# A change to a kernel

A Trainium2 kernel in raw Bass. Each change is traced through the code before it is run; then its result is given, and at the end why.

## The inputs

From the reference program:

~~~python
kernel_name = 'mk_gnn_ffn_d2_gnn_r8_a59c07'
~~~

The reference program's inputs, by name, type and shape:

~~~text
x: float32 [6250, 256]
src: int32 [206250]
dst: int32 [206250]
L0_gnn_W: float32 [256, 256]
L0_gnn_b: float32 [256]
L0_gnn_gamma: float32 [256]
L0_gnn_beta: float32 [256]
L0_ffn_router_w: float32 [8, 256]
L0_ffn_w1: float32 [8, 256, 256]
L0_ffn_b1: float32 [8, 256]
L0_ffn_w2: float32 [8, 256, 256]
L0_ffn_b2: float32 [8, 256]
L1_gnn_W: float32 [256, 256]
L1_gnn_a_src: float32 [4, 64]
L1_gnn_a_dst: float32 [4, 64]
L1_gnn_bias_gat: float32 [256]
L1_gnn_W_res: float32 [256, 256]
L1_gnn_b_res: float32 [256]
L1_gnn_gamma: float32 [256]
L1_gnn_beta: float32 [256]
L1_ffn_gate_w: float32 [256, 8]
L1_ffn_gate_b: float32 [8]
L1_ffn_w1: float32 [8, 256, 1024]
L1_ffn_b1: float32 [8, 1024]
L1_ffn_w2: float32 [8, 1024, 256]
L1_ffn_b2: float32 [8, 256]
~~~

## The kernel

This version passes the check below. Parts that the changes do not touch are left out, as marked.

~~~python
from contextlib import ExitStack
import concourse.bass as bass
from concourse import mybir
ALU = mybir.AluOpType
ACT = mybir.ActivationFunctionType
AX_X = mybir.AxisListType.X
F32 = mybir.dt.float32
BF16 = mybir.dt.bfloat16
I32 = mybir.dt.int32
U32 = mybir.dt.uint32
P = 128
NODES = 6250
D = 256
KC = D // P
NB = -(-NODES // P)
TAIL = NODES - (NB - 1) * P
EDGES = 206250
T = 2
GROUP = T * P
NG = -(-EDGES // GROUP)
# ... lines 21 to 23 left out
PAD_DST = 8191
STEPS = NG + NB - 1
W = 16
SPW = W // T
NW = -(-STEPS // SPW)
STEPS4 = NW * SPW
SQ = -(-STEPS4 // P)
BANK = 512
H = 4
C = D // H
HW_ = C + 1
RW = H * HW_
RA = RW + H
WH = W * H
MASK = 3 * P + 2
LN_EPS = 1e-5
E = 8
NEG = -1.0e38
# ... lines 42 to 46 left out
        self.eng, self.sem, self.base = eng, sem, 0
        self.i, self.per, self.k = 0, None, 0
    def begin(self, i=0, per=None):
        assert self.k == 0
        self.i, self.per, self.k = i, per, 0
    def link(self, ins):
        self.k += 1
        ins.then_inc(self.sem, 1)
        self.eng.wait_ge(self.sem, self.i * (self.per or 0) + (self.base + self.k))
# ... lines 56 to 64 left out
    def mark(self, ins):
        self.note(ins)
        return self.k
    def need(self, k):
        self.eng.wait_ge(self.sem, self.i * (self.per or 0) + (self.base + k))
# ... lines 70 to 75 left out
def at_least(eng, sem, n):
    if not isinstance(n, int) or n > 0:
        eng.wait_ge(sem, n)
def starts_of(nc, eng, g, first, count, n):
    row = g["rank_of_step"][0:1, n, bass.ds(first, count)]
    scale = (RA, 3 * H)[n]
    _, values = nc.values_load_multi_w_load_instructions(
        row, engines=[eng.engine], min_val=0, max_val=(NB - 1) * scale,
        skip_runtime_bounds_check_because="a rank of at most NB - 1, times the width of one")
    return values
def rows_of(nc, eng, g, i, count, n):
    _, values = nc.values_load_multi_w_load_instructions(
        g["block_of_rank"][0:1, n, bass.ds(i, count)], engines=[eng.engine], min_val=0, max_val=(NB - 1) * (P, D)[n],
        skip_runtime_bounds_check_because="a block number of at most NB - 1, times the width of one")
    return values
def row_of(nc, eng, g, i):
    return rows_of(nc, eng, g, i, 1, 0)[0]
def tile_at(t, i, width):
    return t[:, bass.ds(i * width, width)]
# ... lines 95 to 100 left out
def memory(nc, ctx, phase, spent=None):
    def sb(name, shape, dt=F32):
        return ctx.enter_context(nc.sbuf_tensor(f"{phase}_{name}", shape, dt))
    def ps(name, width):
        return ctx.enter_context(nc.psum_tensor(f"{phase}_{name}", [P, 512], F32))[:, 0:width]
    def sem(name):
        made = ctx.enter_context(nc.semaphore(f"{phase}_{name}"))
        if spent is not None:
            spent.append(made)
        return made
    return sb, ps, sem
def start_phase(nc, a, g):
    with ExitStack() as ctx:
# ... lines 114 to 120 stand in the diff
        pidx_i = sb("pidx_i", [P, 1], I32)
        pidx = sb("pidx", [P, 1])
        spos_i = sb("spos_i", [P, SQ], I32)
        spos = sb("spos", [P, SQ])
# ... lines 125 to 130 left out
        far = sb("far", [P, 1])
        earlier = sb("earlier", [P, P])
        step_back = sb("step_back", [P, P])
        corner = sb("corner", [P, P])
        groups_in = sb("groups_in", [P, 1])
        ends_at = sb("ends_at", [P, NB])
        groups_before = sb("groups_before", [P, 1])
        visits = sb("visits", [P, 1])
        key = sb("key", [P, 1])
        spread = sb("spread", [P, 2, NB])
        ahead_of = sb("ahead_of", [P, 2, NB])
        rank = sb("rank", [P, 1])
        begin = sb("begin", [P, 1])
        finish = sb("finish", [P, 1])
        block_group = sb("block_group", [P, 2])
        at_rank = sb("at_rank", [P, NB])
        pidx_wide = sb("pidx_wide", [P, P])
        within = sb("within", [P, SQ * P])
        blk = sb("blk", [P, SQ])
        block_at = sb("block_at", [NB, 1])
        grp = sb("grp", [P, SQ])
# ... lines 152 to 163 stand in the diff
        work = [sb(f"work{k}", [P, 3, GROUP]) for k in range(2)]
        masks = sb("masks", [P, SQ * T, MASK], BF16)
        drow = sb("drow", [P, SQ, GROUP], BF16)
        ends = sb("ends", [P, 2, SQ * T])
        span = sb("span", [NW, 2, W + 2])
        step_flags = sb("step_flags", [NW, 4, W])
        head_flags = sb("head_flags", [NW, 4, H, W])
        zero_row = sb("zero_row", [1, 2])
        stats = sb("stats", [P, NB, 6])
        mean = sb("mean", [P, NB])
        var = sb("var", [P, NB])
        half = sb("half", [P, NB])
        offset = sb("offset", [P, NB])
        w_in = sb("w_in", [P, KC, D])
# ... lines 178 to 184 stand in the diff
        DEEP = 6
        parts = [sb(f"parts{k}", [P, 3, D], BF16) for k in range(DEEP)]
        step_ps = [ps(f"step_ps{k}", 512)[0:1, :] for k in range(2)]
        small_ps = ps("small_ps", 512)
        blk_ps = small_ps[:, 0:2 * SQ].rearrange("p (q n) -> p q n", n=2)
        groups_ps = small_ps[:, 28:29]
        below_ps = small_ps[:, 30:31]
        block_at_ps = small_ps[0:NB, 31:32]
        spread_ps = small_ps[:, 32:32 + 2 * NB].rearrange("p (n b) -> p n b", n=2)
        perm_ps = small_ps[:, 130:130 + NB]
        ends_ps = small_ps[:, 180:180 + NB]
        total_ps = small_ps[:, 230:230 + NB]
# ... lines 197 to 203 stand in the diff
        own = sem("own")
        iotas = sem("iotas")
# ... lines 206 to 208 left out
        x_in = [sem(f"x_in{k}") for k in range(SETS)]
        consts = sem("consts")
# ... lines 211 to 215 left out
        within_ready = sem("within_ready")
        blocks_counted = sem("blocks_counted")
        groups_known = sem("groups_known")
        blocks_known = sem("blocks_known")
        reach_known = sem("reach_known")
        edges_in, *deg_in = g["row_fetches"]
        deg_used = sem("deg_used")
# ... lines 223 to 226 left out
        masks_out = sem("masks_out")
        span_in = sem("span_in")
        flags_ready = sem("flags_ready")
# ... lines 230 to 234 left out
        xn_ready = sem("xn_ready")
        xn_turned = sem("xn_turned")
# ... lines 237 to 247 stand in the diff
            return [slice(c, min(c + BANK, n)) for c in range(0, n, BANK)]
        @block.gpsimd
        def _(pool):
            nc.gpsimd.iota(pidx_i[:, :], [[1, 1]], base=0, channel_multiplier=1).then_inc(iotas, 1)
# ... lines 252 to 271 stand in the diff
            with nc.allow_non_contiguous_dma(reason="the last destination of each group"):
# ... lines 273 to 306 stand in the diff
        @block.vector
        def _(dve):
            v = nc.vector
            ch = Chain(dve, own)
            v.memset(last_i[:, SQ - 1:SQ], PAD_DST).then_inc(pads_ready, 1)
            v.memset(zero_row[:, :], 0.0)
            v.memset(masks[:, :, 0:1], NEG)
# ... lines 314 to 320 stand in the diff
            ch.link(v.tensor_copy(iota_f[:, :], iota_i))
            v.tensor_scalar(g["upper"][:, :], iota_f[:, 0:P], pidx[:, 0:1], None, ALU.is_ge).then_inc(consts, 1)
# ... lines 323 to 330 left out
            v.tensor_scalar(g["ident"][:, :], iota_f[:, 0:P], pidx[:, 0:1], None, ALU.is_equal).then_inc(consts, 1)
# ... lines 332 to 343 left out
            v.tensor_scalar(spread[:, 0, :], g["ident"][:, 0:NB], key[:, 0:1], None, ALU.mult)
            v.tensor_scalar(spread[:, 1, :], g["ident"][:, 0:NB], visits[:, 0:1], None, ALU.mult).then_inc(keys_ready, 1)
            v.tensor_copy(spos[:, :], spos_i[:, :])
            dve.wait_ge(keys_spread, 1)
# ... lines 348 to 389 stand in the diff
                ch.note(v.tensor_tensor(mean[:, c], stats[:, c, 1], stats[:, c, 4], ALU.add))
                ch.note(v.tensor_tensor(half[:, c], stats[:, c, 1], stats[:, c, 4], ALU.subtract))
                ch.link(v.tensor_tensor(var[:, c], stats[:, c, 2], stats[:, c, 5], ALU.add))
                ch.note(v.tensor_scalar(mean[:, c], mean[:, c], 0.5, None, ALU.mult))
                ch.link(v.scalar_tensor_tensor(half[:, c], half[:, c], 0.25, half[:, c], ALU.mult, ALU.mult))
                v.scalar_tensor_tensor(var[:, c], var[:, c], 1.0 / D, half[:, c], ALU.mult, ALU.add).then_inc(var_ready, 1)
            def set_scales(m):
                c = slice(m * SET, (m + 1) * SET)
                dve.wait_ge(root_ready, m + 1)
                ch.link(v.reciprocal(var[:, c], var[:, c]))
                v.scalar_tensor_tensor(offset[:, c], mean[:, c], -1.0, var[:, c], ALU.mult, ALU.mult).then_inc(scales_ready, 1)
            def edge_work(q):
                at_least(dve, edges_turned, 3 * (q - 1))
                ds_, nx_ = dst_s[:, q, 0:GROUP], dst_s[:, q, 1:GROUP + 1]
                v.tensor_copy(work[q % 2][:, 0, :], src_s[:, q, :])
                ch.link(v.tensor_scalar(work[q % 2][:, 1, :], ds_, blk[:, q:q + 1], None, ALU.subtract))
                v.tensor_tensor(work[q % 2][:, 2, :], ds_, nx_, ALU.not_equal).then_inc(work_ready, 1)
                v.tensor_scalar(drow[:, q, :], work[q % 2][:, 1, :], -1.0, float(P), ALU.max, ALU.min)
            def tile_masks():
                for q in range(SQ):
                    d3 = dst_s[:, q, 0:GROUP].rearrange("p (t e) -> p t e", t=T)
                    m = masks[:, q * T:(q + 1) * T, :]
                    v.tensor_copy(ends[:, 0, q * T:(q + 1) * T], d3[:, :, 0])
                    v.tensor_copy(ends[:, 1, q * T:(q + 1) * T], d3[:, :, P - 1])
                    v.tensor_tensor(m[:, :, 1:P], d3[:, :, 1:P], d3[:, :, 0:P - 1], ALU.not_equal)
                    v.tensor_tensor(m[:, :, P + 2:2 * P + 2], d3, d3[:, :, 0:1].broadcast_to([P, T, P]), ALU.not_equal)
                    v.tensor_tensor(m[:, :, 2 * P + 2:3 * P + 2], d3, d3[:, :, P - 1:P].broadcast_to([P, T, P]), ALU.not_equal)
                dve.drain()
                v.tensor_scalar(masks[:, :, 1:P], masks[:, :, 1:P], NEG, None, ALU.mult)
                v.tensor_scalar(masks[:, :, P + 2:3 * P + 2], masks[:, :, P + 2:3 * P + 2], NEG, None, ALU.mult).then_inc(masks_ready, 1)
            def count_set(m):
                dve.wait_ge(deg_in[m % 2], 16 * SET * (m // 2 + 1))
                for i in range(SET):
# ... lines 423 to 478 stand in the diff
            def take_root(m):
                c = slice(m * SET, (m + 1) * SET)
                act.wait_ge(var_ready, m + 1)
                s.activation(var[:, c], var[:, c], ACT.Sqrt, bias=g["eps"][:, 0:1]).then_inc(root_ready, 1)
            def keep_edges(n):
                q, arr = divmod(n, 3)
                act.wait_ge(edges_turned, n + 1)
                out = g["edges"][arr][:, q * P * T:(q + 1) * P * T].rearrange("e (s t) -> e t s", t=T)
                s.copy(out, edge_ps[:, :, :]).then_inc(edges_kept, 1)
            def norm(i):
                if i % SET == 0:
                    act.wait_ge(scales_ready, i // SET + 1)
# ... lines 491 to 493 left out
            def move(i):
                act.wait_ge(xn_turned, i + 1)
                at_least(act, rows_ready, i - 1)
# ... lines 497 to 531 stand in the diff
            pe.wait_ge(hot_ready, 1)
            pe.wait_ge(consts, 2)
# ... lines 534 to 539 left out
            pe.wait_ge(consts, 3)
# ... lines 541 to 550 left out
            pe.wait_ge(within_ready, 1)
            for q in range(SQ):
# ... lines 553 to 558 stand in the diff
            def turn(i):
# ... lines 560 to 564 left out
            def rows(i):
# ... lines 566 to 570 left out
            def turn_edges(n):
                q, arr = divmod(n, 3)
                pe.wait_ge(work_ready, q + 1)
                at_least(pe, edges_kept, n)
# ... lines 575 to 598 stand in the diff
        v.bn_stats(stats[:, bass.ds(i * 6, 6)], xf[:, bass.ds(i * pitch, D)])
    st = stats[:, :].rearrange("p (b s) -> p b s", s=6)
    dve.drain()
# ... lines 602 to 607 left out
def flow_phase(nc, a, g):
    with ExitStack() as ctx:
        sb, ps, sem = memory(nc, ctx, "flow")
        RING = 14
# ... lines 612 to 620 left out
        index = g["edges"][0]
        rows = [sb(f"rows{k}", [P, T, 3 * D], BF16) for k in range(RING)]
# ... lines 623 to 639 left out
        xn = sb("xn", [P, D])
# ... lines 641 to 647 left out
        rest = sb("rest", [P, E])
# ... lines 649 to 666 left out
        left = sb("left", [P, NB, H])
# ... lines 668 to 686 left out
        rows_out = [sem(f"rows_out{k}") for k in range(2)]
# ... lines 688 to 734 left out
        def _(sp):
# ... lines 736 to 754 left out
            def load(n, c):
                k = (c + PER) % PER
                at = row_of(nc, sp, g, n)
                if has(n, PER):
                    sp.wait_ge(x_out[k % 2], (n - k % 2) * 8 - 16)
                sp.dma_start(x_blk[k][:, :], a["x"][bass.ds(at, P), :]).then_inc(x_loaded[k], 16)
            def store(b, c):
                k = (c + PER) % PER
                at = row_of(nc, sp, g, b)
                sp.wait_ge(rows_ready, b + 1)
                sp.dma_start(g["table1"][bass.ds(at, P), :], row[k % 2][:, :]).then_inc(rows_out[k % 2], 16)
                sp.wait_ge(res_ready, b + 1)
                sp.dma_start(g["x_mid"][bass.ds(at, P), :], x_blk[k][:, :]).then_inc(x_out[k % 2], 16)
                sp.dma_start(g["residual"][bass.ds(at, P), :], res[k % 2][:, :]).then_inc(rows_out[k % 2], 16)
# ... lines 769 to 795 left out
                v.tensor_scalar(down[:, :], g["iota"][:, 0:E], -1.0, float(E), ALU.mult, ALU.add)
# ... lines 797 to 819 left out
                ch.link(v.scalar_tensor_tensor(node[:, :], tile_at(g["acc"], n, RA)[:, 0:D], g["dinv"][:, bass.ds(n, 1)],
                                               bias[:, :], ALU.mult, ALU.add))
# ... lines 822 to 938 left out
            v.tensor_copy(iota_ps[:, :], g["iota"][:, :])
# ... lines 940 to 1128 left out
def gat_steps_phase(nc, a, g):
    with ExitStack() as ctx:
        sb, ps, sem = memory(nc, ctx, "gat_steps")
        RING = 4
# ... lines 1133 to 1137 left out
        index = g["edges"][0]
        rows = [sb(f"rows{k}", [P, W, RA]) for k in range(RING)]
        onehot = [sb(f"onehot{k}", [P, W, P]) for k in range(2)]
        onehot_t = sb("onehot_t", [P, W * P], BF16)
        drow = [sb(f"drow{k}", [P, W * P], BF16) for k in range(2)]
        mask = [sb(f"mask{k}", [WH, MASK], BF16) for k in range(2)]
        flags = [sb(f"flags{k}", [1, 4, H, W]) for k in range(2)]
# ... lines 1145 to 1168 left out
        far = [sb(f"far{n}", [P, H]) for n in range(2)]
# ... lines 1170 to 1265 left out
            def load(w, k):
                at_least(sp, max_ready, w - 1)
                for h in range(H):
                    sp.dma_start(mask[k][h * W:(h + 1) * W, :], g["masks"][bass.ds(w * W, W), :]).then_inc(flags_in[k], 16)
                sp.dma_start(flags[k][:, :, :, :].rearrange("one n h t -> one (n h t)"), g["flags"][bass.ds(w, 1), :]
                             ).then_inc(flags_in[k], 16)
                at_least(sp, onehot_t_ready, w - 1)
                sp.dma_start(drow[k][:, :], g["drow"].rearrange("s e -> (s e)")[bass.ds(w * (W * P), W * P)].partition_broadcast(P)
                             ).then_inc(flags_in[k], 16)
# ... lines 1275 to 1279 left out
            def store(k):
                at = row_of(nc, sp, g, k)
                sp.wait_ge(normed[1], k + 1)
                sp.dma_start(g["ends_x"][bass.ds(at, P), 0:D], x_new[:, :]).then_inc(stored, 16)
                sp.dma_start(g["ends_x"][bass.ds(at, P), D:2 * D], tile_at(g["acc"], k, RA)[:, 0:D]).then_inc(stored, 16)
# ... lines 1285 to 1472 left out
            v.tensor_copy(iota_ps[:, 0:P], g["iota"][:, :])
            v.tensor_copy(iota_ps[:, P:P + 1], g["pidx"][:, :])
# ... lines 1475 to 1483 left out
            ch.note(v.tensor_scalar(absent[:, :], g["dinv"][:, :], 0.9, -1.0e30, ALU.is_ge, ALU.mult))
# ... lines 1485 to 1522 left out
                acc = headed_one(tile_at(g["acc"], k, RA)[:, 0:RW])
# ... lines 1524 to 1533 left out
                src, out = ((node[:, :], node[:, :]), (x_new[:, :], tile_at(g["acc"], k, RA)[:, 0:D]))[n]
# ... lines 1535 to 1631 left out
                    ins = t.transpose(xt_ps[:, c, :], tile_at(g["acc"], k, RA)[:, c * P:(c + 1) * P], g["ident"][:, :])
# ... lines 1633 to 1678 left out
def expert_phase(nc, a, g, out):
    with ExitStack() as ctx:
        sb, ps, sem = memory(nc, ctx, "expert")
        NT = -(-CAP // P)
# ... lines 1683 to 1697 left out
        before = sb("before", [P, NB, E])
        one = sb("one", [P, NB])
# ... lines 1700 to 1704 left out
        index = sb("index", [P, NB], I32)
# ... lines 1706 to 1766 left out
            def load(e):
                k = e % 2
                at_least(sp, down_ready, (e - 1) * NT)
                sp.dma_start(w1[k][:, :, :], a["L1_ffn_w1"][e * D:(e + 1) * D, :].rearrange("(c p) f -> p c f", p=P)
                             ).then_inc(weights_in[k], 16)
                sp.dma_start(w2[k][:, :, :], a["L1_ffn_w2"][e * F:(e + 1) * F, :].rearrange("(c p) d -> p c d", p=P)
                             ).then_inc(weights_in[k], 16)
# ... lines 1774 to 1817 left out
                v.tensor_scalar(down[:, :], g["iota"][:, 0:E], -1.0, float(E), ALU.mult, ALU.add)
                v.tensor_scalar(lane[:, :], g["iota"][:, 0:E], float(PITCH), None, ALU.mult)
# ... lines 1820 to 1836 left out
                v.tensor_tensor(ahead[:, :, :], g["later"][:, :].unsqueeze(2).broadcast_to([NB, NB, E]),
                                totals[:, :].unsqueeze(1).broadcast_to([NB, NB, E]), ALU.mult).then_inc(ahead_ready, 1)
# ... lines 1839 to 1853 left out
                ch.link(v.tensor_tensor(in_cell[:, b, :], g["iota"][:, 0:CELLS].unsqueeze(1).broadcast_to([P, CHUNK, CELLS]),
                                        cell[:, 1, b].unsqueeze(2).broadcast_to([P, CHUNK, CELLS]), ALU.is_equal))
                v.tensor_tensor(at_lane[:, b, :], g["iota"][:, :].unsqueeze(1).broadcast_to([P, CHUNK, P]),
                                cell[:, 0, b].unsqueeze(2).broadcast_to([P, CHUNK, P]), ALU.is_equal)
# ... lines 1858 to 1991 left out
def program(nc, a, out):
    with ExitStack() as whole:
        def sb(name, shape, dt=F32, ctx=whole):
            return ctx.enter_context(nc.sbuf_tensor(name, shape, dt))
        g = {"table0": nc.dram_tensor("table0", [NB * P, 3 * D], BF16).ap(),
             "table1": nc.dram_tensor("table1", [NB * P, RW], F32).ap(),
             "residual": nc.dram_tensor("residual", [NB * P, D], F32).ap(),
             "x_mid": nc.dram_tensor("x_mid", [NB * P, D], F32).ap(),
             "masks": nc.dram_tensor("masks", [SQ * P * T, MASK], BF16).ap(),
             "drow": nc.dram_tensor("drow", [SQ * P, GROUP], BF16).ap(),
             "ends": nc.dram_tensor("ends", [2, 1 + SQ * P * T], F32).ap(),
             "flags": nc.dram_tensor("flags", [NW, 4 * H * W], F32).ap(),
             "ends_x": nc.dram_tensor("ends_x", [NB * P, 2 * D], F32).ap(),
             "iota": sb("iota", [P, P]), "pidx": sb("pidx", [P, 1]),
             "ident": sb("ident", [P, P]),
# ... lines 2007 to 2014 left out
            g["rank_of_step"] = sb("rank_of_step", [1, 2, SQ * P], I32, graph)
            g["block_of_rank"] = sb("block_of_rank", [1, 2, NB], I32, graph)
            g["name"] = sb("name", [P, NB], F32, graph)
            g["later"] = sb("later", [NB, NB], F32, graph)
            g["dinv"] = sb("dinv", [P, NB], F32, graph)
# ... lines 2020 to 2023 left out
                g["acc"] = sb("acc", [P, NB * RA], F32, graph)
# ... lines 2025 to 2055 left out
            aps["dst_rows"] = nc.dram_tensor("in_dst_rows", rows.shape, mybir.dt.from_np(rows.dtype), kind="ExternalInput").ap()
# ... lines 2057 to 2064 left out
~~~

## The check

Each version is built for the chip and then run in the instruction-level simulator with its race detector on. The run must end, and the outputs must be finite and agree with the reference within bounds. A version can fail by a data race, a semaphore race, a deadlock, NaN or inf, wrong values, a read of memory that it has not written, or a refusal by the build. The simulator fills memory that was never written with NaN and refuses most reads of bytes that still belong to an earlier tile. The race detector takes semaphore waits and drains, with what follows from them, as order. Queue order serves between TensorE's matmuls and transposes, except in the row-tile case below; on another engine it does not order a compute instruction's write after an earlier compute instruction's read, whatever the distance. It also counts as data races, when nothing orders them, two engines on one PSUM bank and 32-partition quadrant, reads included; two matmuls from different row tiles of one tiling mode into one bank and quadrant; and two Pool instructions in which different Q7 cores both read or both write the same 16 partitions, the cores being counted from each operand's start partition. A wait on an engine's compute instruction covers its earlier compute instructions. Most reads of SBUF or PSUM bytes last written under another tensor's name are refused, padding included.

## Change 1, to the kernel above

~~~diff
--- before.py
+++ after.py
@@ -114,7 +114,9 @@
         sb, ps, sem = memory(nc, ctx, "start", g["spent"])
         SET = 7
         SETS = NB // SET
-        EDGES_AT = (1, 3, 5)
+        EDGES_AT = (2, 4, 6)
+        LAG = 3 * SET
+        FIRST = 2
         LAST = NGP - (SQ - 1) * P
         assert SETS * SET == NB and EDGES % GROUP and 0 < LAST <= P
         iota_f = sb("iota_f", [P, SQ * P])
@@ -152,12 +154,13 @@
         grp_i = sb("grp_i", [P, SQ], I32)
         total = sb("total", [P, NB])
         upto = sb("upto", [P, NB])
-        reach = sb("reach", [P, 2, NB])
+        reach = sb("reach", [P, 2, NB + 1])
         reach_i = sb("reach_i", [P, NB], I32)
-        reach_next = sb("reach_next", [P, 2, NB])
+        rank_of_block = sb("rank_of_block", [1, NB], I32)
         hit = sb("hit", [P, SET, GROUP], BF16)
         hot = hit[:, :, :].rearrange("p s e -> p (s e)").rearrange("p (n q e) -> p n q e", n=2, e=P)
         degree = sb("degree", [P, NB])
+        dinv_n = sb("dinv_n", [P, NB])
         dinv_t = sb("dinv_t", [NB, P])
         dst_s = sb("dst_s", [P, SQ, GROUP + 1], I32)
         src_s = sb("src_s", [P, SQ, GROUP], I32)
@@ -178,7 +181,7 @@
         w_t = sb("w_t", [P, KC, D])
         xn = [sb(f"xn{k}", [P, D]) for k in range(2)]
         xn_t = [w_in[:, k, :].rearrange("p (c n) -> p c n", c=KC) for k in range(2)]
-        left = xn
+        left = [sb(f"left{k}", [P, D]) for k in range(2)]
         with ExitStack() as counted:
             deg_rows = [counted.enter_context(nc.sbuf_tensor(f"start_deg_rows{k}", [P, SET, GROUP + 1], I32)) for k in range(2)]
         iota_i = deg_rows[0][:, :, :].rearrange("p s e -> p (s e)")[:, 0:SQ * P]
@@ -197,7 +200,8 @@
         upto_ps = small_ps[:, 280:280 + NB]
         dinv_t_ps = small_ps[0:NB, 330:330 + P]
         dinv_ps = small_ps[:, 460:460 + NB]
-        reach_ps = small_ps[:, 32:32 + 2 * NB]
+        reach_ps = [small_ps[:, 32 + 2 * SET * m:32 + 2 * SET * (m + 1)].rearrange("p (n b) -> p n b", n=2) for m in range(SETS)]
+        rank_ps = small_ps[0:1, 180:180 + NB]
         edge_ps = ps("edge_ps", T * P).rearrange("p (t e) -> p t e", t=T)
         xt_ps = [ps(f"xt_ps{k}", 512).rearrange("p (c n) -> p c n", c=KC) for k in range(2)]
         row_ps = [ps(f"row_ps{k}", D) for k in range(2)]
@@ -237,11 +241,19 @@
         xn_t_ready = sem("xn_t_ready")
         rows_ready = sem("rows_ready")
         rows_kept = sem("rows_kept")
-        reach_ready = sem("reach_ready")
-        degrees = sem("degrees")
-        dinv_ready = sem("dinv_ready")
+        set_counted = sem("set_counted")
+        steps_ready = sem("steps_ready")
+        degree_ready = sem("degree_ready")
+        degree_rooted = sem("degree_rooted")
+        dinv_known = sem("dinv_known")
+        dinv_turned = sem("dinv_turned")
+        dinv_kept = sem("dinv_kept")
+        dinv_ranked = sem("dinv_ranked")
         high_ready = sem("high_ready")
+        left_ready = sem("left_ready")
+        mid_ready = sem("mid_ready")
         parts_ready = sem("parts_ready")
+        self_ready = sem("self_ready")
         rows_out = [sem(f"rows_out{k}") for k in range(DEEP)]
         block = ctx.enter_context(nc.Block())
         def cuts(n):
@@ -252,20 +264,36 @@
             nc.gpsimd.iota(iota_i, [[1, SQ * P]], base=0, channel_multiplier=0).then_inc(iotas, 1)
             nc.gpsimd.iota(spos_i[:, :], [[P, SQ]], base=0, channel_multiplier=1).then_inc(iotas, 1)
             nc.gpsimd.iota(nid_i[:, :], [[P, NB]], base=0, channel_multiplier=1).then_inc(iotas, 1)
+            def degree_rows(m):
+                at_least(pool, deg_used, m - 1)
+                for i in range(SET):
+                    nc.gpsimd.indirect_dma_start(
+                        out=deg_rows[m % 2][:, i, :], out_offset=None, in_=a["dst_rows"][:, :],
+                        in_offset=bass.IndirectOffsetOnAxis(ap=reach_i[:, m * SET + i:m * SET + i + 1], axis=0)
+                        ).then_inc(deg_in[m % 2], 16)
+            def own_rows(m):
+                _, at = nc.values_load_multi_w_load_instructions(
+                    rank_of_block[0:1, m * SET:(m + 1) * SET], engines=[pool.engine], min_val=0, max_val=(NB - 1) * RA,
+                    skip_runtime_bounds_check_because="a rank of at most NB - 1, times the width of one")
+                pool.wait_ge(dinv_known, m + 1)
+                for i in range(m * SET, (m + 1) * SET):
+                    pool.wait_ge(rows_kept, i + 1)
+                    nc.gpsimd.tensor_tensor(g["acc"][:, bass.ds(at[i - m * SET], D)], g["x"][:, i, :],
+                                            dinv_n[:, i:i + 1].broadcast_to([P, D]), ALU.mult).then_inc(self_ready, 1)
+            pool.wait_ge(reach_known, 1)
+            degree_rows(0)
+            degree_rows(1)
             pool.wait_ge(groups_known, 1)
             for q in range(SQ):
                 for out, arr in ((dst_s[:, q, :], a["dst_rows"]), (src_s[:, q, :], a["src"])):
                     nc.gpsimd.indirect_dma_start(
                         out=out, out_offset=None, in_=arr[:, :],
                         in_offset=bass.IndirectOffsetOnAxis(ap=grp_i[:, q:q + 1], axis=0)).then_inc(edges_in, 16)
-            pool.wait_ge(reach_known, 1)
-            for b in range(NB):
-                m, i = divmod(b, SET)
-                if i == 0:
-                    at_least(pool, deg_used, m - 1)
-                nc.gpsimd.indirect_dma_start(
-                    out=deg_rows[m % 2][:, i, :], out_offset=None, in_=a["dst_rows"][:, :],
-                    in_offset=bass.IndirectOffsetOnAxis(ap=reach_i[:, b:b + 1], axis=0)).then_inc(deg_in[m % 2], 16)
+            for m in range(2, SETS):
+                degree_rows(m)
+            pool.wait_ge(blocks_known, 1)
+            for m in range(SETS):
+                own_rows(m)
         @block.sync
         def _(sp):
             sp.wait_ge(pads_ready, 1)
@@ -273,34 +301,42 @@
                 sp.dma_start(last_i[:, 0:SQ - 1], a["dst"][0:(SQ - 1) * P, GROUP - 1:GROUP].rearrange("(q p) one -> p (q one)", p=P)
                              ).then_inc(last_in, 16)
                 sp.dma_start(last_i[0:LAST, SQ - 1:SQ], a["dst"][(SQ - 1) * P:NGP, GROUP - 1:GROUP]).then_inc(last_in, 16)
+            def load(m):
+                c = slice(m * SET, (m + 1) * SET)
+                sp.dma_start(g["x"][:, c, :], a["x"].rearrange("(b p) d -> p b d", p=P)[:, c, :]).then_inc(x_in[m], 16)
+            def store(m):
+                for i in range(m * SET, (m + 1) * SET):
+                    sp.wait_ge(parts_ready, i + 1)
+                    sp.dma_start(g["table0"][i * P:(i + 1) * P, :], parts[i % DEEP][:, :, :].rearrange("p s d -> p (s d)")
+                                 ).then_inc(rows_out[i % DEEP], 16)
+            load(0)
             sp.dma_start(w_in[:, :, :], a["L0_gnn_W"].rearrange("(o p) k -> p o k", p=P)).then_inc(w_loaded, 16)
-            sp.wait_ge(blocks_known, 1)
-            for m in range(SETS):
-                for i, at in enumerate(rows_of(nc, sp, g, m * SET, SET, 0)):
-                    sp.dma_start(g["x"][:, m * SET + i, :], a["x"][bass.ds(at, P), :]).then_inc(x_in[m], 16)
+            for m in range(1, SETS):
+                load(m)
+            sp.wait_ge(consts, 1)
             with nc.allow_non_contiguous_dma(reason="the ends of each tile"):
                 for n in range(2):
                     sp.dma_start(g["ends"][n:n + 1, 0:1], zero_row[:, 0:1]).then_inc(masks_out, 16)
+                for m in range(0, SETS - 3):
+                    store(m)
                 sp.wait_ge(masks_ready, 1)
+                for n in range(2):
+                    sp.dma_start(g["ends"][n, 1:1 + SQ * P * T].rearrange("(q p t) -> p q t", p=P, t=T),
+                                 ends[:, n, :].rearrange("p (q t) -> p q t", t=T)).then_inc(masks_out, 16)
                 sp.dma_start(g["masks"].rearrange("(q p t) c -> p q t c", p=P, t=T),
                              masks[:, :, :].rearrange("p (q t) c -> p q t c", t=T)).then_inc(masks_out, 16)
                 sp.dma_start(g["drow"].rearrange("(q p) e -> p q e", p=P), drow[:, :, :]).then_inc(masks_out, 16)
-                for n in range(2):
-                    sp.dma_start(g["ends"][n, 1:1 + SQ * P * T].rearrange("(q p t) -> p q t", p=P, t=T),
-                                 ends[:, n, :].rearrange("p (q t) -> p q t", t=T)).then_inc(masks_out, 16)
+                store(SETS - 3)
                 sp.wait_ge(masks_out, 16 * 6)
                 for n in range(2):
                     row = g["ends"][n, 0:NW * W].rearrange("(w t) -> w t", t=W)
                     sp.dma_start(span[:, n, 0:W], row).then_inc(span_in, 16)
                     tail = g["ends"][n, W:W + NW * W].rearrange("(w t) -> w t", t=W)
                     sp.dma_start(span[:, n, W:W + 2], tail[:, 0:2]).then_inc(span_in, 16)
+            store(SETS - 2)
             sp.wait_ge(flags_ready, 1)
             sp.dma_start(g["flags"][:, :], head_flags[:, :, :, :].rearrange("w n h t -> w (n h t)")).then_inc(masks_out, 16)
-            for m in range(SETS):
-                for i, at in enumerate(rows_of(nc, sp, g, m * SET, SET, 0), m * SET):
-                    sp.wait_ge(parts_ready, i + 1)
-                    sp.dma_start(g["table0"][bass.ds(at, P), :], parts[i % DEEP][:, :, :].rearrange("p s d -> p (s d)")
-                                 ).then_inc(rows_out[i % DEEP], 16)
+            store(SETS - 1)
             for k in range(DEEP):
                 sp.wait_ge(rows_out[k], 16 * len(range(k, NB, DEEP)))
             sp.wait_ge(masks_out, 16 * 7)
@@ -314,7 +350,7 @@
             v.memset(masks[:, :, P:P + 2], NEG)
             v.memset(g["ones"][:, :], 1.0)
             v.memset(ones_b[:, :], 1.0)
-            v.memset(reach_next[:, :, :], 0.0)
+            v.memset(reach[:, :, 0:1], 0.0)
             v.memset(g["eps"][:, :], LN_EPS).then_inc(consts, 1)
             dve.wait_ge(iotas, 4)
             ch.link(v.tensor_copy(pidx[:, :], pidx_i[:, :]))
@@ -348,42 +384,47 @@
             v.tensor_copy(upto[:, :], upto_ps[:, :])
             v.tensor_copy(total[:, :], total_ps[:, :])
             ch.link(v.tensor_tensor(groups_before[:, :], below_ps[:, :], groups_in[:, :], ALU.subtract))
-            ch.link(v.tensor_scalar(ahead_of[:, 0, :], spread_ps[:, 0, :], key[:, 0:1], None, ALU.is_lt))
-            ch.link(v.tensor_tensor(ahead_of[:, 1, :], spread_ps[:, 1, :], ahead_of[:, 0, :], ALU.mult))
-            v.reduce_sum(rank[:, :], ahead_of[:, 0, :], AX_X)
-            ch.link(v.reduce_sum(begin[:, :], ahead_of[:, 1, :], AX_X))
-            ch.link(v.tensor_tensor(begin[:, :], begin[:, :], far[:, :], ALU.add))
-            ch.link(v.tensor_tensor(finish[:, :], begin[:, :], visits[:, :], ALU.add))
-            ch.link(v.tensor_scalar(within[:, :], iota_f[:, :], begin[:, 0:1], None, ALU.is_ge))
-            v.tensor_copy(block_group[:, 0:1], pidx[:, :])
-            v.tensor_tensor(block_group[:, 1:2], groups_before[:, :], begin[:, :], ALU.subtract)
-            v.tensor_scalar(at_rank[:, :], iota_f[:, 0:NB], rank[:, 0:1], None, ALU.is_equal)
-            ch.link(v.scalar_tensor_tensor(within[:, :], iota_f[:, :], finish[:, 0:1], within[:, :], ALU.is_lt, ALU.mult))
-            dve.sem_inc(within_ready, 1)
-            ch.link(v.tensor_tensor_scan(reach[:, 0, :], total[:, :], total[:, :], 0.0, ALU.add, ALU.bypass))
-            ch.link(v.tensor_tensor(reach[:, 0, :], reach[:, 0, :], total[:, :], ALU.subtract))
-            ch.link(v.tensor_tensor(reach[:, 0, :], reach[:, 0, :], upto[:, :], ALU.add))
-            dve.wait_ge(blocks_counted, 1)
-            v.tensor_copy(block_at[:, :], block_at_ps[:, :])
-            ch.link(v.tensor_tensor(grp[:, :], spos[:, :], blk_ps[:, :, 1], ALU.add))
-            v.tensor_scalar(grp_i[:, :], grp[:, :], float(NG), None, ALU.min).then_inc(groups_known, 1)
-            for n, scale in enumerate((P, D)):
-                ins = v.tensor_scalar(g["block_of_rank"][:, n, :], perm_ps[0:1, :], float(scale), None, ALU.mult)
-            ins.then_inc(blocks_known, 1)
-            v.tensor_copy(reach_i[:, :], reach[:, 0, :]).then_inc(reach_known, 1)
-            v.tensor_scalar(g["name"][:, :], perm_ps[:, :], float(P), pidx[:, 0:1], ALU.mult, ALU.add)
-            v.tensor_scalar(g["later"][:, :], perm_ps[0:NB, :], block_at[:, 0:1], None, ALU.is_gt)
-            ch.link(v.tensor_scalar(blk[:, :], blk_ps[:, :, 0], float(P), None, ALU.mult))
-            for k, c in enumerate(cuts(SQ * P)):
-                for n, scale in enumerate((RA, 3 * H)):
-                    v.tensor_scalar(g["rank_of_step"][:, n, c], step_ps[k][:, 0:c.stop - c.start], float(scale), None, ALU.mult)
-            v.tensor_copy(g["iota"][:, :], iota_f[:, 0:P])
-            v.tensor_copy(g["pidx"][:, :], pidx[:, :])
-            v.tensor_tensor(step_back[:, :], g["ident"][:, :], earlier[:, :], ALU.subtract)
-            v.tensor_scalar(corner[:, :], corner[:, :], -1.0, None, ALU.mult)
+            up_to = reach[:, 0, 1:NB + 1]
+            ch.link(v.tensor_tensor_scan(up_to, total[:, :], total[:, :], 0.0, ALU.add, ALU.bypass))
+            ch.link(v.tensor_tensor(up_to, up_to, total[:, :], ALU.subtract))
+            ch.link(v.tensor_tensor(up_to, up_to, upto[:, :], ALU.add))
+            v.tensor_copy(reach_i[:, :], up_to).then_inc(reach_known, 1)
+            def ranks():
+                ch.link(v.tensor_scalar(ahead_of[:, 0, :], spread_ps[:, 0, :], key[:, 0:1], None, ALU.is_lt))
+                ch.link(v.tensor_tensor(ahead_of[:, 1, :], spread_ps[:, 1, :], ahead_of[:, 0, :], ALU.mult))
+                v.reduce_sum(rank[:, :], ahead_of[:, 0, :], AX_X)
+                ch.link(v.reduce_sum(begin[:, :], ahead_of[:, 1, :], AX_X))
+                ch.link(v.tensor_tensor(begin[:, :], begin[:, :], far[:, :], ALU.add))
+                ch.link(v.tensor_tensor(finish[:, :], begin[:, :], visits[:, :], ALU.add))
+                ch.link(v.tensor_scalar(within[:, :], iota_f[:, :], begin[:, 0:1], None, ALU.is_ge))
+                v.tensor_copy(block_group[:, 0:1], pidx[:, :])
+                v.tensor_tensor(block_group[:, 1:2], groups_before[:, :], begin[:, :], ALU.subtract)
+                v.tensor_scalar(at_rank[:, :], iota_f[:, 0:NB], rank[:, 0:1], None, ALU.is_equal)
+                ch.link(v.scalar_tensor_tensor(within[:, :], iota_f[:, :], finish[:, 0:1], within[:, :], ALU.is_lt, ALU.mult))
+                dve.sem_inc(within_ready, 1)
+            def places():
+                dve.wait_ge(blocks_counted, 1)
+                ch.link(v.tensor_tensor(grp[:, :], spos[:, :], blk_ps[:, :, 1], ALU.add))
+                v.tensor_scalar(grp_i[:, :], grp[:, :], float(NG), None, ALU.min).then_inc(groups_known, 1)
+                v.tensor_scalar(blk[:, :], blk_ps[:, :, 0], float(P), None, ALU.mult)
+                v.tensor_tensor(step_back[:, :], g["ident"][:, :], earlier[:, :], ALU.subtract)
+                v.tensor_scalar(corner[:, :], corner[:, :], -1.0, None, ALU.mult)
+                v.tensor_scalar(rank_of_block[:, :], rank_ps[:, :], float(RA), None, ALU.mult).then_inc(blocks_known, 1)
+            def orders():
+                v.tensor_copy(block_at[:, :], block_at_ps[:, :])
+                for n, scale in enumerate((P, D)):
+                    v.tensor_scalar(g["block_of_rank"][:, n, :], perm_ps[0:1, :], float(scale), None, ALU.mult)
+                v.tensor_scalar(g["name"][:, :], perm_ps[:, :], float(P), pidx[:, 0:1], ALU.mult, ALU.add)
+                dve.drain()
+                v.tensor_scalar(g["later"][:, :], perm_ps[0:NB, :], block_at[:, 0:1], None, ALU.is_gt)
+                for k, c in enumerate(cuts(SQ * P)):
+                    for n, scale in enumerate((RA, 3 * H)):
+                        v.tensor_scalar(g["rank_of_step"][:, n, c], step_ps[k][:, 0:c.stop - c.start], float(scale), None, ALU.mult)
+                v.tensor_copy(g["iota"][:, :], iota_f[:, 0:P])
+                v.tensor_copy(g["pidx"][:, :], pidx[:, :])
             def set_stats(m):
                 c = slice(m * SET, (m + 1) * SET)
-                dve.wait_ge(x_in[m], 16 * SET)
+                dve.wait_ge(x_in[m], 16)
                 for b in range(m * SET, (m + 1) * SET):
                     v.bn_stats(stats[:, b, :], g["x"][:, b, :])
                 dve.drain()
@@ -423,56 +464,83 @@
                     b = m * SET + i
                     v.tensor_scalar(hit[:, i, :], deg_rows[m % 2][:, i, 0:GROUP], nid[:, b:b + 1], None, ALU.is_le)
                 dve.drain().then_inc(deg_used, 1)
-                ch.link(v.reduce_sum(reach[:, 1, m * SET:(m + 1) * SET], hit[:, :, :], AX_X))
-            def split(i):
+                v.reduce_sum(reach[:, 1, 1 + m * SET:1 + (m + 1) * SET], hit[:, :, :], AX_X).then_inc(set_counted, 1)
+            def degrees(m):
+                c = slice(m * SET, (m + 1) * SET)
+                dve.wait_ge(steps_ready, m + 1)
+                ch.link(v.tensor_scalar(degree[:, c], reach_ps[m][:, 0, :], float(GROUP), 1.0, ALU.mult, ALU.add))
+                v.tensor_tensor(degree[:, c], degree[:, c], reach_ps[m][:, 1, :], ALU.add).then_inc(degree_ready, 1)
+            def inverse(m):
+                c = slice(m * SET, (m + 1) * SET)
+                dve.wait_ge(degree_rooted, m + 1)
+                v.reciprocal(dinv_n[:, c], degree[:, c]).then_inc(dinv_known, 1)
+            def rest(i):
                 k = i % 2
                 dve.wait_ge(high_ready, i + 1)
-                ch.link(v.tensor_tensor(left[k][:, :], tile_at(g["acc"], i, RA)[:, 0:D], parts[i % DEEP][:, 0, :], ALU.subtract))
-                ch.link(v.tensor_copy(parts[i % DEEP][:, 1, :], left[k][:, :]))
-                v.tensor_tensor(parts[i % DEEP][:, 2, :], left[k][:, :], parts[i % DEEP][:, 1, :], ALU.subtract).then_inc(parts_ready, 1)
+                v.scalar_tensor_tensor(left[k][:, :], g["x"][:, i, :], dinv_n[:, i:i + 1], parts[i % DEEP][:, 0, :], ALU.mult,
+                                       ALU.subtract).then_inc(left_ready, 1)
+            def low(i):
+                dve.wait_ge(left_ready, i + 1)
+                dve.wait_ge(mid_ready, i + 1)
+                v.tensor_tensor(parts[i % DEEP][:, 2, :], left[i % 2][:, :], parts[i % DEEP][:, 1, :], ALU.subtract
+                                ).then_inc(parts_ready, 1)
+            def split(m):
+                for i in range(m * SET, (m + 1) * SET):
+                    if i == 0:
+                        dve.wait_ge(dinv_known, m + 1)
+                    rest(i)
+                    if i:
+                        low(i - 1)
+            def flags():
+                dve.wait_ge(span_in, 64)
+                head, tail = span[:, 0, :], span[:, 1, :]
+                jump, fwd, bwd, wide = (step_flags[:, n, :] for n in range(4))
+                n1 = ch.mark(v.tensor_tensor(jump, head[:, 1:W + 1], tail[:, 0:W], ALU.not_equal))
+                n2 = ch.mark(v.tensor_tensor(wide, head[:, 1:W + 1], tail[:, 1:W + 1], ALU.not_equal))
+                ch.need(n1)
+                n1 = ch.mark(v.memset(step_flags[0:1, 0, 0:1], 1.0))
+                ch.need(n2)
+                n2 = ch.mark(v.tensor_tensor(fwd[:, 1:W], jump[:, 1:W], wide[:, 0:W - 1], ALU.max))
+                n3 = ch.mark(v.tensor_tensor(bwd[:, 0:W - 1], jump[:, 1:W], wide[:, 1:W], ALU.max))
+                n4 = ch.mark(v.memset(fwd[:, 0:1], 1.0))
+                n5 = ch.mark(v.memset(bwd[:, W - 1:W], 1.0))
+                ch.need(n5)
+                v.tensor_scalar(head_flags[:, :, :, :], step_flags[:, :, :].unsqueeze(2).broadcast_to([NW, 4, H, W]), NEG, None,
+                                ALU.mult).then_inc(flags_ready, 1)
             set_stats(0)
+            ranks()
+            set_scales(0)
             set_stats(1)
-            set_scales(0)
+            places()
             set_scales(1)
-            dve.wait_ge(edges_in, 32 * SQ)
-            for q in range(SQ):
-                edge_work(q)
-                if q + 2 < SETS:
-                    set_stats(q + 2)
-                if q == SQ - 1:
+            for m in range(SETS + 3):
+                if 0 < m < SETS - 1:
+                    set_scales(m + 1)
+                if 0 <= m - 2 < SETS:
+                    inverse(m - 2)
+                if m + 2 < SETS:
+                    set_stats(m + 2)
+                if m == FIRST:
+                    dve.wait_ge(edges_in, 32 * SQ)
+                if 0 <= m - FIRST < SQ:
+                    edge_work(m - FIRST)
+                if m == SETS:
                     tile_masks()
-                if q:
-                    count_set(q - 1)
-                if 0 < q < SETS - 1:
-                    set_scales(q + 1)
-            count_set(SETS - 1)
-            v.tensor_copy(reach_next[:, :, 1:NB], reach[:, :, 0:NB - 1]).then_inc(reach_ready, 1)
-            dve.wait_ge(degrees, 1)
-            ch.link(v.tensor_scalar(degree[:, :], reach_ps[:, 0:NB], float(GROUP), 1.0, ALU.mult, ALU.add))
-            v.tensor_tensor(degree[:, :], degree[:, :], reach_ps[:, NB:2 * NB], ALU.add).then_inc(degrees, 1)
-            dve.wait_ge(degrees, 3)
-            v.reciprocal(degree[:, :], degree[:, :]).then_inc(degrees, 1)
-            dve.wait_ge(degrees, 5)
-            v.tensor_copy(dinv_t[:, :], dinv_t_ps[:, :]).then_inc(degrees, 1)
-            dve.wait_ge(degrees, 7)
-            v.tensor_copy(g["dinv"][:, :], dinv_ps[:, :]).then_inc(dinv_ready, 1)
-            dve.wait_ge(span_in, 64)
-            head, tail = span[:, 0, :], span[:, 1, :]
-            jump, fwd, bwd, wide = (step_flags[:, n, :] for n in range(4))
-            n1 = ch.mark(v.tensor_tensor(jump, head[:, 1:W + 1], tail[:, 0:W], ALU.not_equal))
-            n2 = ch.mark(v.tensor_tensor(wide, head[:, 1:W + 1], tail[:, 1:W + 1], ALU.not_equal))
-            ch.need(n1)
-            n1 = ch.mark(v.memset(step_flags[0:1, 0, 0:1], 1.0))
-            ch.need(n2)
-            n2 = ch.mark(v.tensor_tensor(fwd[:, 1:W], jump[:, 1:W], wide[:, 0:W - 1], ALU.max))
-            n3 = ch.mark(v.tensor_tensor(bwd[:, 0:W - 1], jump[:, 1:W], wide[:, 1:W], ALU.max))
-            n4 = ch.mark(v.memset(fwd[:, 0:1], 1.0))
-            n5 = ch.mark(v.memset(bwd[:, W - 1:W], 1.0))
-            ch.need(n5)
-            v.tensor_scalar(head_flags[:, :, :, :], step_flags[:, :, :].unsqueeze(2).broadcast_to([NW, 4, H, W]), NEG, None,
-                            ALU.mult).then_inc(flags_ready, 1)
-            for i in range(NB):
-                split(i)
+                if 0 <= m - 3 < SETS:
+                    split(m - 3)
+                if m == SETS + 1:
+                    flags()
+                if 0 <= m - 1 < SETS:
+                    degrees(m - 1)
+                if m < SETS:
+                    count_set(m)
+                if m == 0:
+                    orders()
+            low(NB - 1)
+            dve.wait_ge(dinv_turned, 1)
+            v.tensor_copy(dinv_t[:, :], dinv_t_ps[:, :]).then_inc(dinv_kept, 1)
+            dve.wait_ge(dinv_ranked, 1)
+            v.tensor_copy(g["dinv"][:, :], dinv_ps[:, :])
         @block.scalar
         def _(act):
             s = nc.scalar
@@ -497,35 +565,43 @@
                 s.copy(xn_t[i % 2][:, :, :], xt_ps[i % 2][:, :, 0:P]).then_inc(xn_t_ready, 1)
             def keep(i):
                 act.wait_ge(rows_ready, i + 1)
-                s.copy(tile_at(g["acc"], i, RA)[:, 0:D], row_ps[i % 2][:, :]).then_inc(rows_kept, 1)
-            def scaled(i):
+                s.copy(g["x"][:, i, :], row_ps[i % 2][:, :]).then_inc(rows_kept, 1)
+            def degree_root(m):
+                c = slice(m * SET, (m + 1) * SET)
+                act.wait_ge(degree_ready, m + 1)
+                s.activation(degree[:, c], degree[:, c], ACT.Sqrt).then_inc(degree_rooted, 1)
+            def high(i):
+                if i % SET == 0:
+                    act.wait_ge(dinv_known, i // SET + 1)
+                act.wait_ge(rows_kept, i + 1)
                 at_least(act, rows_out[i % DEEP], 16 * (i // DEEP))
-                rows = tile_at(g["acc"], i, RA)[:, 0:D]
-                s.activation(parts[i % DEEP][:, 0, :], rows, ACT.Copy, scale=g["dinv"][:, i:i + 1])
-                s.activation(rows, rows, ACT.Copy, scale=g["dinv"][:, i:i + 1]).then_inc(high_ready, 1)
+                s.activation(parts[i % DEEP][:, 0, :], g["x"][:, i, :], ACT.Copy, scale=dinv_n[:, i:i + 1]).then_inc(high_ready, 1)
+            def middle(i):
+                act.wait_ge(left_ready, i + 1)
+                s.copy(parts[i % DEEP][:, 1, :], left[i % 2][:, :]).then_inc(mid_ready, 1)
             act.wait_ge(w_turned, 1)
             s.copy(w_t[:, :, :], xt_ps[0][:, :, :]).then_inc(w_ready, 1)
             take_root(0)
             take_root(1)
             act.wait_ge(w_ready, 1)
-            for i in range(NB + 2):
+            for i in range(NB + LAG + 1):
                 m, at = divmod(i, SET)
                 if at == 0 and 0 < m < SETS - 1:
                     take_root(m + 1)
+                if at == 2 and 0 <= m - 2 < SETS:
+                    degree_root(m - 2)
                 if i < NB:
                     norm(i)
                 if 0 <= i - 1 < NB:
                     move(i - 1)
-                if 0 <= i - 2:
+                if 0 <= i - 2 < NB:
                     keep(i - 2)
-                if at in EDGES_AT and m < SQ:
-                    keep_edges(3 * m + EDGES_AT.index(at))
-            act.wait_ge(degrees, 2)
-            s.activation(degree[:, :], degree[:, :], ACT.Sqrt).then_inc(degrees, 1)
-            act.wait_ge(dinv_ready, 1)
-            act.wait_ge(rows_kept, NB)
-            for i in range(NB):
-                scaled(i)
+                if 0 <= i - LAG < NB:
+                    high(i - LAG)
+                if 0 <= i - LAG - 1 < NB:
+                    middle(i - LAG - 1)
+                if at in EDGES_AT and 0 <= m - FIRST < SQ:
+                    keep_edges(3 * (m - FIRST) + EDGES_AT.index(at))
         @block.tensor
         def _(pe):
             t = nc.tensor
@@ -553,6 +629,7 @@
                 t.matmul(blk_ps[:, q, :], within[:, q * P:(q + 1) * P], block_group[:, :], start=True, stop=True)
             t.matmul(perm_ps[:, :], pidx_wide[:, :], at_rank[:, :], start=True, stop=True)
             t.matmul(block_at_ps[:, :], at_rank[:, :], pidx[:, :], start=True, stop=True)
+            t.matmul(rank_ps[:, :], rank[:, 0:1], g["ident"][:, 0:NB], start=True, stop=True)
             for k, c in enumerate(cuts(SQ * P)):
                 ins = t.matmul(step_ps[k][:, 0:c.stop - c.start], rank[:, 0:1], within[:, c], start=True, stop=True)
             ins.then_inc(blocks_counted, 1)
@@ -575,24 +652,28 @@
                 for tt in range(T):
                     ins = t.transpose(edge_ps[:, tt, :], work[q % 2][:, arr, tt * P:(tt + 1) * P], g["ident"][:, :])
                 ins.then_inc(edges_turned, 1)
+            def steps(m):
+                pe.wait_ge(set_counted, m + 1)
+                for n in range(2):
+                    t.matmul(reach_ps[m][:, n, :], step_back[:, :], reach[:, n, 1 + m * SET:1 + (m + 1) * SET], start=True, stop=False)
+                    ins = t.matmul(reach_ps[m][:, n, :], corner[:, :], reach[:, n, m * SET:(m + 1) * SET], start=False, stop=True)
+                ins.then_inc(steps_ready, 1)
             pe.wait_ge(w_ready, 1)
             assert SQ == SETS
-            for i in range(NB + 1):
+            for i in range(NB + LAG):
                 if i < NB:
                     turn(i)
-                if i:
+                if 0 <= i - 1 < NB:
                     rows(i - 1)
                 m, at = divmod(i, SET)
-                if at in EDGES_AT and m < SQ:
-                    turn_edges(3 * m + EDGES_AT.index(at))
-            pe.wait_ge(reach_ready, 1)
-            reach_flat, next_flat = (r[:, :, :].rearrange("p n b -> p (n b)") for r in (reach, reach_next))
-            t.matmul(reach_ps[:, :], step_back[:, :], reach_flat, start=True, stop=False)
-            t.matmul(reach_ps[:, :], corner[:, :], next_flat, start=False, stop=True).then_inc(degrees, 1)
-            pe.wait_ge(degrees, 4)
-            t.matmul(dinv_t_ps[:, :], degree[:, :], g["ident"][:, :], start=True, stop=True).then_inc(degrees, 1)
-            pe.wait_ge(degrees, 6)
-            t.matmul(dinv_ps[:, :], dinv_t[:, :], at_rank[0:NB, :], start=True, stop=True).then_inc(degrees, 1)
+                if at == SET - 1 and 0 <= m - 1 < SETS:
+                    steps(m - 1)
+                if at in EDGES_AT and 0 <= m - FIRST < SQ:
+                    turn_edges(3 * (m - FIRST) + EDGES_AT.index(at))
+            pe.wait_ge(dinv_known, SETS)
+            t.matmul(dinv_t_ps[:, :], dinv_n[:, :], g["ident"][:, :], start=True, stop=True).then_inc(dinv_turned, 1)
+            pe.wait_ge(dinv_kept, 1)
+            t.matmul(dinv_ps[:, :], dinv_t[:, :], at_rank[0:NB, :], start=True, stop=True).then_inc(dinv_ranked, 1)
 def emit_stats(nc, dve, ch, xf, pitch, stats, mean, var, half, var_ready):
     v = nc.vector
     with dve.Fori(0, NB) as i:
~~~

### Trace

1. Hunks in order.
 - Constants: `EDGES_AT` becomes (2, 4, 6); `LAG` = 21 and `FIRST` = 2 are new.
 - Buffers: `reach` widens to NB + 1; `rank_of_block`, `dinv_n` and a separate `left` pair are new; `reach_next` goes.
 - PSUM: seven `reach_ps[m]` views in `small_ps` columns 32 to 129; `rank_ps` takes columns 180 to 228.
 - Semaphores: `set_counted`, `steps_ready`, `degree_*`, `dinv_*`, `left_ready`, `mid_ready` and `self_ready` replace `degrees`, `dinv_ready` and `reach_ready`.
 - Pool: the degree rows of sets 0 and 1 are fetched first, and `own_rows` writes `g["acc"]`.
 - SP: x is loaded a set at a time in node order; stores are spread.
 - DVE: the setup becomes `ranks`, `places` and `orders`; the main loop is pipelined over m = 0..9.
 - ACT: `keep` writes `g["x"]`; `high` and `middle` are new.
 - PE: `rank_ps` matmul, `steps(m)`, later dinv matmuls.

2. Sizes. NB = 49, SET = SETS = 7, NG = 806, STEPS = 854, NW = 107, STEPS4 = 856, SQ = 7. The last `reach_ps` ends at 32 + 98 = 130, where `perm_ps` starts, so the columns are disjoint from `perm_ps`. `spread_ps` occupied those columns and is read in `ranks()`, which precedes the `within_ready` increment. All of `small_ps` is one 2 KiB bank, however. The Trainium skill's PSUM page makes bank × quadrant the unit of collision between two engines, whatever the columns.

3. Loads. `load(m)` is one DMA giving 16, and `dve.wait_ge(x_in[m], 16)` matches it. `reach[:, :, 0:1]` is set to zero; columns 1 to 49 of row 0 come from the scan, and those of row 1 from `count_set`. No `reach` column that `steps(m)` reads is left unwritten: its second matmul reads columns 7m..7m+6, and those are complete at `set_counted` m + 1.

4. `rank_ps` reads `rank` and `ident`. `reduce_sum(rank…)` precedes `dve.sem_inc(within_ready, 1)` behind a linked instruction, and PE waits for `within_ready`. DVE reads `rank_ps` after `blocks_counted`, incremented by the last matmul of that run. This one holds.

5. Does any DVE read of `small_ps` overlap PE's `steps(m)`? For `degrees(m-1)` and `steps(m)`, m = 1: iteration 1 runs `degrees(0)` before `count_set(1)`, and `steps(1)` waits for `set_counted` ≥ 2 from the latter. That wait covers the reads of `reach_ps[0]`. The pattern repeats up to `degrees(5)` before `count_set(6)`; `degrees(6)` has no later `steps`, and the dinv matmul waits for `dinv_known` 7, behind it.

6. The same question for `orders()`. In iteration m = 0 the DVE order is `set_stats(2)`, `count_set(0)`, then `if m == 0: orders()`. `orders` reads `block_at_ps` and `perm_ps`, both in `small_ps`, and increments no semaphore. `count_set(0)` has already incremented `set_counted` to 1 on its `reduce_sum`.

 PE reaches `steps(0)` at i = 13 (m = 1, at = 6), with `pe.wait_ge(set_counted, 1)`. That wait covers DVE only through the `reduce_sum`.

7. Can something else bring PE past `orders`? The next DVE increment after `orders` is in `set_scales(2)` of iteration 1, and `scales_ready` 3 comes only after it. ACT asks for `scales_ready` 3 in `norm(14)`, at its i = 14. PE at i = 13 does `turn(13)` and `rows(12)`, which depend on `norm(13)` (needing `scales_ready` 2, given before the loop) and `move(12)`. `take_root(2)` at i = 7 needs `var_ready` 3 from `set_stats(2)`, ahead of `orders`. `turn_edges` starts only at i = 16. The bodies of `turn` and `rows` are left out, but `orders` has no increment of its own that they could wait on, and the next DVE increments serve iteration 1.

 So PE's matmul into columns 32 to 45 of `small_ps` and DVE's reads of `perm_ps` share the bank and quadrants with no order. This is a data race.

8. The parts pipeline. DVE issues `rest(i)` then `low(i-1)`. Around i = 2: `rest(1)`, `low(0)`, `rest(2)`, `low(1)`. `low(0)` reads `left[0]`; `rest(2)` writes `left[0]`. Between them stands only `dve.wait_ge(high_ready, 3)`.

 `high(2)` on ACT waits for `dinv_known`, `rows_kept` 3 and, through `at_least`, nothing from `rows_out` since 2 // 6 = 0. None of these follows `low(0)`. For a middle i = 20, `high(20)` waits for the store of block 14, not for `low(18)`. So the write after read on DVE rests on queue order alone, which the check does not take on this engine. ACT's own read in `middle(i-2)` is covered, since `low(i-2)` waited for `mid_ready`. The removed `split` kept its spacing through two `ch.link` calls per block.

9. `dinv_n` in `rest(i)`: only i = 0 waits directly for `dinv_known`. Suspicion: a read after write from i = 7 on. `high(7)` waits for `dinv_known` 2, and `rest(7)` waits for `high_ready` 8, so order follows through ACT.

10. `g["x"]` overwritten by `keep(i)`: readers are `bn_stats`, covered by `var_ready` and then `scales_ready`, and ACT's `norm(i)`, whose result passes through PE back to `rows_ready`. Pool reads `g["x"]` only after `rows_kept` i + 1. Pool's tensor operands all start at partition 0 in SBUF, so each core stays on its own 16 partitions, and no PSUM operand is used.

11. Deadlock check at the join. DVE `degrees(0)` in iteration 1 needs `steps(0)`, at PE i = 13, needing scales of set 1 only: available. `set_scales(m+1)` in iteration m precedes `degrees(m-1)`, and PE's `steps(m-1)` falls at i = 7m + 6, needing scales of set m. No cycle shows. `deg_used` and the Pool fetches follow the same order.

12. Ranking. Step 7 comes first in program order: the set 0 counts release PE before `orders()` has read the same bank. Step 8 recurs from block 2 on. Both are missing happens-before edges, independent of values, and both belong to one class. The forecast is a data race, first as a PSUM bank conflict between `steps(0)` and `orders()`, or else on `left`.

Verdict before the run: it fails with a data race (chance of passing: 6 in 100).

### Result

The version failed with a data race.

~~~text
PsumBankConflict: PSUM bank conflict (core 0): PE WRITE(start_small_ps) and the earlier DVE READ(start_small_ps) both use PSUM bank 2, partitions 0-31, and nothing orders them: the earlier instruction is DVE instruction #110 and engine PE is only synchronized with DVE instructions through #105.
Prior Instruction I-949 : DVE TensorScalarPtr out=[dt.float32@later_set:[[49, 49], [1, 49]]] in=[dt.float32@start_small_ps_set+130:[[512, 49], [1, 49]], dt.float32@start_block_at_set:[[1, 49], [1, 1]]] op0=AluOpType.is_gt reverse0=False op1=AluOpType.bypass reverse1=False apply_transpose=False is_tensor_scalar_addr=False is_scalar_tensor_tensor=False is_tensor_tensor_scan=False negate_second_output=False 
Current Instruction I-2302 :  PE Matmult wait:S[start_set_counted]>=1 out=[dt.float32@start_small_ps_set+32:[[512, 128], [1, 7]]] in=[dt.float32@start_reach_set+1:[[100, 128], [1, 7]], dt.float32@start_step_back_set:[[128, 128], [1, 128]]] start_tensor_calc=True stop_tensor_calc=False tile_size=(128, 128) tile_position=(0, 0) 
~~~

## Trying a fix

Steps 6 and 7: I-949 is the `g["later"]` read in `orders()`, DVE #110; I-2302 is `steps(0)`, synchronized only through #105. `orders()` must precede `count_set(0)`. Also mended: step 8's `left`, early `drow` store, `parts` overlaying live `deg_rows`, and `middle(0)` blocking `degree_root(1)`.

~~~diff
--- before.py
+++ after.py
@@ -166,5 +166,4 @@
         src_s = sb("src_s", [P, SQ, GROUP], I32)
         work = [sb(f"work{k}", [P, 3, GROUP]) for k in range(2)]
-        masks = sb("masks", [P, SQ * T, MASK], BF16)
         drow = sb("drow", [P, SQ, GROUP], BF16)
         ends = sb("ends", [P, 2, SQ * T])
@@ -183,9 +182,10 @@
         xn_t = [w_in[:, k, :].rearrange("p (c n) -> p c n", c=KC) for k in range(2)]
         left = [sb(f"left{k}", [P, D]) for k in range(2)]
+        DEEP = 6
+        parts = [sb(f"parts{k}", [P, 3, D], BF16) for k in range(DEEP)]
         with ExitStack() as counted:
             deg_rows = [counted.enter_context(nc.sbuf_tensor(f"start_deg_rows{k}", [P, SET, GROUP + 1], I32)) for k in range(2)]
         iota_i = deg_rows[0][:, :, :].rearrange("p s e -> p (s e)")[:, 0:SQ * P]
-        DEEP = 6
-        parts = [sb(f"parts{k}", [P, 3, D], BF16) for k in range(DEEP)]
+        masks = sb("masks", [P, SQ * T, MASK], BF16)
         step_ps = [ps(f"step_ps{k}", 512)[0:1, :] for k in range(2)]
         small_ps = ps("small_ps", 512)
@@ -326,6 +326,6 @@
                 sp.dma_start(g["masks"].rearrange("(q p t) c -> p q t c", p=P, t=T),
                              masks[:, :, :].rearrange("p (q t) c -> p q t c", t=T)).then_inc(masks_out, 16)
+                store(SETS - 3)
                 sp.dma_start(g["drow"].rearrange("(q p) e -> p q e", p=P), drow[:, :, :]).then_inc(masks_out, 16)
-                store(SETS - 3)
                 sp.wait_ge(masks_out, 16 * 6)
                 for n in range(2):
@@ -347,6 +347,4 @@
             v.memset(last_i[:, SQ - 1:SQ], PAD_DST).then_inc(pads_ready, 1)
             v.memset(zero_row[:, :], 0.0)
-            v.memset(masks[:, :, 0:1], NEG)
-            v.memset(masks[:, :, P:P + 2], NEG)
             v.memset(g["ones"][:, :], 1.0)
             v.memset(ones_b[:, :], 1.0)
@@ -448,4 +446,6 @@
                 v.tensor_scalar(drow[:, q, :], work[q % 2][:, 1, :], -1.0, float(P), ALU.max, ALU.min)
             def tile_masks():
+                v.memset(masks[:, :, 0:1], NEG)
+                v.memset(masks[:, :, P:P + 2], NEG)
                 for q in range(SQ):
                     d3 = dst_s[:, q, 0:GROUP].rearrange("p (t e) -> p t e", t=T)
@@ -478,4 +478,5 @@
                 k = i % 2
                 dve.wait_ge(high_ready, i + 1)
+                at_least(dve, parts_ready, i - 1)
                 v.scalar_tensor_tensor(left[k][:, :], g["x"][:, i, :], dinv_n[:, i:i + 1], parts[i % DEEP][:, 0, :], ALU.mult,
                                        ALU.subtract).then_inc(left_ready, 1)
@@ -533,8 +534,8 @@
                 if 0 <= m - 1 < SETS:
                     degrees(m - 1)
+                if m == 0:
+                    orders()
                 if m < SETS:
                     count_set(m)
-                if m == 0:
-                    orders()
             low(NB - 1)
             dve.wait_ge(dinv_turned, 1)
@@ -589,5 +590,5 @@
                 if at == 0 and 0 < m < SETS - 1:
                     take_root(m + 1)
-                if at == 2 and 0 <= m - 2 < SETS:
+                if at == 0 and 0 <= m - 2 < SETS:
                     degree_root(m - 2)
                 if i < NB:
~~~

`set_counted` 1 now covers `orders()`, and `parts_ready` i - 1 covers `low(i-2)`. `store(4)` ends behind `edge_work(6)`, so `drow` is whole. `masks`, untouched until m = 7, replaces `parts` over `deg_rows`; 10808 bytes fit in 14392, so space shrinks. `degree_root` at i = 7m precedes `middle(7(m-3))`, breaking the cycle. The risk is another tight wait between ACT and DVE, or an unseen race in `own_rows`; passing looks somewhat likelier than not. Chance of passing: 66 in 100.

The patched version passed the check.

The run confirms the patched version as a whole under the check; it was not run on a chip. The patch cures the fault: `orders()` now precedes the `set_counted` increment that `steps(0)` waits for. It gives up the overlap of `steps(0)` with the `g["rank_of_step"]` copies, which read only `step_ps` and could have stayed after `count_set(0)`. The hunks for `left`, `drow`, `deg_rows` and `degree_root` rest on the code: no run tested any alone.

## Why change 1 failed

The deciding rule, from the check and the Trainium skill's PSUM page, is that two engines conflict by bank and quadrant, not by bytes. The earlier kernel was safe: its reach matmuls followed `pe.wait_ge(reach_ready, 1)`, incremented after all those reads. A run on a chip could go wrong too: the page says overlapping TensorE writes and VectorE reads of one bank and quadrant raise PSUM_COLLISION and mostly give readers wrong data.

The trace in hindsight. The forecast was right. Step 6 decided it, with step 7 showing that nothing else held PE back. Step 7 left the bodies of `turn` and `rows` unseen, and the message settles that they add no order.

One false detail is in step 8: "`high(2)` on ACT waits for `dinv_known`". The code waits only `if i % SET == 0`, so `high(2)` waits directly just for `rows_kept` 3. The conclusion stands: nothing orders `low(0)` before `rest(2)` on `left[0]`. The first run stopped before that fault; the patched version closes it with a wait on `parts_ready`.

Step 11's "No cycle shows" is also false by the code. At i = 22 ACT's `middle(0)` waits for `rest(0)`, which DVE issues in iteration 3 only after `inverse(1)`; that waits for `degree_root(1)`, which ACT reaches at i = 23. No run got that far before the patch.

The trace also passed over `drow`: `tile_masks()` gives `masks_ready` at m = 7, but `edge_work(6)` writes the last part of `drow` at m = 8, while SP's store followed only waits that are met by m = 7: `masks_ready`, and `parts_ready` up to 28 in `store(3)`. It passed over `parts` as well, which lay on the bytes that `deg_rows` had given back: `high(0)` can write there while later sets are still being fetched and counted.

To carry over. When a late wait on a whole phase is split into per-set counters, check that every other engine's access to the same PSUM bank and 32-partition quadrant, reads of other columns included, is still ordered before or after each write there, by the new counter or by another chain of waits.
